# A change to a kernel

A Trainium2 kernel in raw Bass. Each change is traced through the code before it is run; then its result is given, and at the end why.

## The inputs

From the reference program:

~~~python
kernel_name = 'mk_cond_seq_d2_seqx_r8_9f6b7b'
~~~

The reference program's inputs, by name, type and shape:

~~~text
x: float32 [128, 32, 128]
cond_1024: float32 [128, 128]
L0_cond_Wqkv: float32 [128, 384]
L0_cond_bqkv: float32 [384]
L0_cond_Wproj: float32 [128, 128]
L0_cond_bproj: float32 [128]
L0_cond_W1: float32 [128, 512]
L0_cond_b1: float32 [512]
L0_cond_W2: float32 [512, 128]
L0_cond_b2: float32 [128]
L0_cond_Wt: float32 [128, 768]
L0_cond_bt: float32 [768]
L0_cond_g1: float32 [128]
L0_cond_be1: float32 [128]
L0_cond_g2: float32 [128]
L0_cond_be2: float32 [128]
L1_cond_norm1_w: float32 [128]
L1_cond_film1_w: float32 [128, 256]
L1_cond_film1_b: float32 [256]
L1_cond_q_w: float32 [128, 128]
L1_cond_q_b: float32 [128]
L1_cond_k_w: float32 [128, 128]
L1_cond_k_b: float32 [128]
L1_cond_v_w: float32 [128, 128]
L1_cond_v_b: float32 [128]
L1_cond_proj_w: float32 [128, 128]
L1_cond_proj_b: float32 [128]
L1_cond_norm2_w: float32 [128]
L1_cond_film2_w: float32 [128, 256]
L1_cond_film2_b: float32 [256]
L1_cond_mlp_w1: float32 [128, 512]
L1_cond_mlp_b1: float32 [512]
L1_cond_mlp_w2: float32 [512, 128]
L1_cond_mlp_b2: float32 [128]
~~~

## The kernel

This version passes the check below. Parts that the changes do not touch are left out, as marked.

~~~python
from contextlib import ExitStack
import concourse.bass as bass
from concourse import mybir
F32 = mybir.dt.float32
ALU = mybir.AluOpType
ACT = mybir.ActivationFunctionType
AX_X = mybir.AxisListType.X
P = 128
D = 128
NB = 128
L = 32
H, HD = 16, 8
FF = 512
NC = FF // P
TB = P // L
NT = NB * L // P
TG = 4
NG = NT // TG
GB = TG * TB
GN = TG * P
HQ = 4
VW = HD + 1
OW = H * VW
# ... lines 24 to 28 left out
W_AT, W_ALL = {}, 0
# ... lines 30 to 32 left out
C_NAMES = [("bt", 6), ("g1", 1), ("be1", 1), ("g2", 1), ("be2", 1), ("bq", 1), ("bk", 1), ("bv", 1), ("b1_0", NC),
           ("n1", 1), ("n2", 1), ("f1b", 2), ("f2b", 2), ("q1b", 1), ("k1b", 1), ("v1b", 1), ("b1_1", NC)]
C_AT, C_ALL = {}, 0
# ... lines 36 to 39 left out
def build(nc, x, cond, weights, columns, rows, out):
    with ExitStack() as ctx:
# ... lines 42 to 47 left out
        X = sb("X", [P, NT, D])
# ... lines 49 to 59 left out
        ident, mask, minus_half = (
            sb("ident", [P, P]), sb("mask", [P, P]), sb("minus_half", [P, TG]))
        kind = sb("kind", [P, 3, 4 * NG])
        stats, mv = sb("stats", [P, TG, 6]), sb("mv", [P, TG, 2])
        v_sb, mk, rstd, shift = (sb(n, [P, 2, TG]) for n in ("v_sb", "mk", "rstd", "shift"))
        sqm = sb("sqm", [P, TG])
        xhat = sb("xhat", [P, 2, GN])
        hA, h = sb("hA", [P, 2, GN]), sb("h", [P, 2, GN])
        Qs = sb("Qs", [P, 2, GN])
        Vs = sb("Vs", [P, 2, TG * OW])
# ... lines 70 to 75 left out
        PT = sb("PT", [P, TG, GN])
        rden, On, OTs = sb("rden", [P, 2, 2 * H]), sb("On", [P, 2, GN]), sb("OTs", [P, 2, GN])
        xg, yG, gb = sb("xg", [P, 2, GN]), sb("yG", [P, GN]), sb("gb", [P, GN])
        max1, nmax1 = sb("max1", [P, TG]), sb("nmax1", [P, 2, TG])
        den1, rden1 = sb("den1", [P, 2, TG]), sb("rden1", [P, TG])
        gT = Qx[:, :, :, :, :].rearrange("p v (n b) a t -> p v n (b a t)", n=NC)
        bank = [ctx.enter_context(nc.psum_tensor(f"bank{i}", [P, 512], F32)) for i in range(8)]
        hT_ps, y_ps = bank[0], bank[1]
        x_in = [sem(f"x_in{i}") for i in range(5)]
        cond_in, col_in, row_in, wt_in, wrest_in, wmlp_in = (sem(n) for n in ("cond_in", "col_in", "row_in", "wt_in", "wrest_in", "wmlp_in"))
# ... lines 86 to 92 left out
        stats_done, mv_done, v_ready, rstd_ready = sem("stats_done"), sem("mv_done"), sem("v_ready"), sem("rstd_ready")
        pool_chain, dve_chain = sem("pool_chain"), sem("dve_chain")
        xhat_ready, hT_ready, hA_ready, h_ready = (
            sem(n) for n in ("xhat_ready", "hT_ready", "hA_ready", "h_ready"))
# ... lines 97 to 102 left out
        s_copied = sem("s_copied")
        s_ready, smax_ready, st_ready, pt_ready, pv_done = (
            sem(n) for n in ("s_ready", "smax_ready", "st_ready", "pt_ready", "pv_done"))
        s_used = [sem(f"s_used{i}") for i in range(2)]
# ... lines 107 to 110 left out
        u_ready, g_ready = sem("u_ready"), sem("g_ready")
        out_done = sem("out_done")
        def w(name, i=0, n=D):
            at = W_AT[name][0] + i * n
            return W[:, at:at + n]
        def c(name, i=0):
            at = C_AT[name][0] + i
            return col[:, at:at + 1]
        def r(name):
            return row[:, R_NAMES.index(name), :]
        def by_tile(ap):
            return ap.rearrange("p (t d) -> p t d", t=TG)
        def by_seq(ap):
            return ap.rearrange("p (b t) -> p b t", t=L)
        def wait(eng, s, n):
            if not isinstance(n, int) or n > 0:
                eng.wait_ge(s, n)
        def group_steps(eng, step, first=1, turns=3):
            for g in range(first):
                step(g, g % 2)
            with eng.Fori(0, turns) as i:
                step(i * 2 + first, first % 2)
                step(i * 2 + first + 1, (first + 1) % 2)
            for g in range(first + 2 * turns, NG):
                step(g, g % 2)
        def known(g, low, high):
            return not isinstance(g, int) or low <= g < high
        def x_group(gg):
            if isinstance(gg, int):
                g = gg % NG
                return slice(g * TG, (g + 1) * TG)
            return bass.ds(((gg) % NG) * TG, TG)
        def x_tile(gg, t):
            if isinstance(gg, int):
                return slice((gg % NG) * TG + t, (gg % NG) * TG + t + 1)
            return bass.ds((gg % NG) * TG + t, 1)
        def seqs(gg):
            if isinstance(gg, int):
                return slice(gg * GB, (gg + 1) * GB)
            return bass.ds(gg * GB, GB)
        def one(gg):
            return slice(gg, gg + 1) if isinstance(gg, int) else bass.ds(gg, 1)
        block = ctx.enter_context(nc.Block())
        @block.sync
        def _(sp):
# ... lines 156 to 158 left out
            sp.dma_start(X[:, 0:TG, :], xv[:, 0:TG, :]).then_inc(x_in[0], 16)
            lo, hi = W_AT["Wt"][0], W_AT["Wproj"][0]
            sp.dma_start(W[:, lo:hi], weights[:, lo:hi]).then_inc(wt_in, 16)
            for g in range(1, 4):
                sp.dma_start(X[:, TG * g:TG * (g + 1), :], xv[:, TG * g:TG * (g + 1), :]).then_inc(x_in[g], 16)
            sp.dma_start(X[:, 4 * TG:, :], xv[:, 4 * TG:, :]).then_inc(x_in[4], 16)
            def spread_q(g, p):
                wait(sp, s_ready, 4 * g - 4)
# ... lines 167 to 169 left out
            def spread_v(g, p, k):
                sp.wait_ge(qkv_moved, 2 * g + 2)
                wait(sp, pv_done, 4 * g - 4)
                sp.dma_start(values_d[p].rearrange("(t x) w -> x t w", x=P),
                             Vs[:, p, :].rearrange("p (t w) -> p t w", t=TG)).then_inc(v_stored[p], 16)
# ... lines 175 to 187 left out
            def spread_gates(n, i, tiles):
                for b in range(TB):
                    sp.dma_start(gate[L * b:L * (b + 1), tiles, D * i:D * (i + 1)],
                                 src[b:b + 1, tiles, D * i:D * (i + 1)].broadcast_to([L, tiles.stop - tiles.start, D])).then_inc(gates_in[n], 16)
# ... lines 192 to 204 left out
            for g in range(NG):
                sp.wait_ge(x_updated, 3 * NG + 2 + g)
                sp.dma_start(ov[:, x_group(g), :], X[:, x_group(g), :]).then_inc(out_done, 16)
            sp.wait_ge(out_done, 16 * NG)
        @block.gpsimd
        def _(pool):
# ... lines 211 to 215 left out
            def power(gg, p):
                pool.wait_ge(v_ready, gg + 1)
                wait(pool, xhat_ready, gg - 1)
                pool.tensor_tensor(rstd[:, p, :], v_sb[:, p, :], minus_half[:, :], ALU.pow).then_inc(pool_chain, 1)
                pool.wait_ge(pool_chain, gg + 2)
                pool.tensor_tensor(shift[:, p, :], mk[:, p, :], rstd[:, p, :], ALU.mult).then_inc(rstd_ready, 1)
            def add_shift(gg, p, phase=0, g=-1):
                pool.wait_ge(hA_ready, gg + 1)
                if phase == 0:
                    wait(pool, qkv_ready, 3 * (g + 1))
                elif phase == 2:
                    pool.wait_ge(qkv1_ready, 3 * (g + 1))
                else:
                    pool.wait_ge(u_ready, NC * ((phase // 2) * NG + g + 1))
                pool.tensor_tensor(by_seq(h[:, p, :]), by_seq(hA[:, p, :]),
                                   B[:, seqs(gg)].unsqueeze(2).broadcast_to([P, GB, L]), ALU.add).then_inc(h_ready, 1)
            def subtract_max(g, t):
                tile = 4 * g + t
                pool.wait_ge(smax_ready, tile + 1)
                pool.tensor_tensor(by_seq(Ss[:, 1, :]), by_seq(Sc[:, :]),
                                   smax[:, 1, :].unsqueeze(2).broadcast_to([P, TB * HQ, L]),
                                   ALU.subtract).then_inc(s_used[1], 1)
            def keep(phase, g, p):
                gg = phase * NG + g
                bias = r(["bproj0", "b2_0", "bproj1", "b2_1"][phase]).unsqueeze(1).broadcast_to([P, TG, D])
                wait(pool, x_updated, gg)
                if phase < 2:
                    wait(pool, xg_ready, gg)
                    pool.tensor_tensor(by_tile(gb[:, :]), gate[:, x_group(g), D * phase:D * (phase + 1)], bias,
                                       ALU.mult).then_inc(gb_ready, 1)
                    pool.wait_ge(gb_ready, gg + 1)
                    pool.tensor_tensor(by_tile(xg[:, p, :]), by_tile(gb[:, :]), X[:, x_group(g), :],
                                       ALU.add).then_inc(xg_ready, 1)
                else:
                    pool.tensor_tensor(by_tile(xg[:, p, :]), X[:, x_group(g), :], bias, ALU.add).then_inc(xg_ready, 1)
            def add_gated(phase, g, p):
                gg = phase * NG + g
                pool.wait_ge(y_used, gg + 2)
                at = x_group(g) if isinstance(g, int) else bass.ds((gg + NG) % NG * TG, TG)
                pool.tensor_tensor(X[:, at, :], by_tile(yG[:, :]), by_tile(xg[:, p, :]), ALU.add).then_inc(x_updated, 1)
# ... lines 256 to 259 left out
            pool.wait_ge(ab_ready, 1)
            add_shift(0, 0)
            pool.memset(Vx[:, 1, :, :, :], 0.0).then_inc(zeros_ready, 1)
            add_shift(1, 1)
            power(2, 0)
            pool.memset(yG[:, :], 0.0).then_inc(x_updated, 1)
            subtract_max(0, 1)
            def attention0(g, p):
                add_shift(g + 2, p, 0, g)
                if known(g, 1, NG):
                    if p == 1:
                        pool.wait_ge(gates_in[1], 16 * TB)
                    keep(0, g, p)
                subtract_max(g, 3)
                power(g + 3, 1 - p)
                first = isinstance(g, int) and g == 0
                if not first:
                    add_gated(0, g - 1, 1 - p)
                if known(g, 0, NG - 1):
                    subtract_max(g + 1, 1)
                if first:
                    for i in range(5):
                        pool.wait_ge(x_in[i], 16)
# ... lines 283 to 290 stand in the diff
                add_shift(2 * NG + g + 2, p, 2, g)
            def mlp(phase):
                def step(g, p):
                    gg = phase * NG + g
                    first = isinstance(g, int) and g == 0
                    if phase == 1 or known(g, 0, 6):
                        add_shift(gg + 2, p, phase, g)
                    if phase == 1 or known(g, 0, 5):
                        power(gg + 3, 1 - p)
                    if phase == 1 and first:
                        pool.wait_ge(gates_in[2], 16 * TB)
                        add_gated(0, 7, 1)
                    elif phase == 1:
                        add_gated(1, g - 1, 1 - p)
                    keep(phase, g, p)
                return step
            group_steps(pool, attention0)
            group_steps(pool, mlp(1))
            group_steps(pool, attention1)
            group_steps(pool, mlp(3), turns=2)
        @block.vector
        def _(dve):
            links = [0]
# ... lines 314 to 329 left out
            link(dve.tensor_reduce(r_sums[:, :], ident[:, :].rearrange("p (n d) -> p n d", d=HD), AX_X, ALU.add))
            link(dve.tensor_reduce(r_mask[:, :], r_sums[:, :].rearrange("p (a r) -> p r a", a=HQ), AX_X, ALU.add))
            def row_stats(gg, tiles=range(TG)):
                for t in tiles:
                    last = dve.bn_stats(stats[:, t, :], X[:, x_tile(gg, t), :])
                if tiles[-1] == TG - 1:
                    last.then_inc(stats_done, 1)
            def aggregate(gg, p):
                for t in range(TG):
                    last = dve.bn_aggr(mv[:, t, :], stats[:, t, :])
                last.then_inc(mv_done, 1)
                dve.wait_ge(mv_done, gg + 1)
                wait(dve, rstd_ready, gg - 1)
                dve.scalar_tensor_tensor(out=sqm[:, :], in0=mv[:, :, 0], scalar=kind[:, 0, one(gg)], in1=mv[:, :, 0],
                                         op0=ALU.mult, op1=ALU.mult).then_inc(dve_chain, 1)
                dve.tensor_scalar(mk[:, p, :], mv[:, :, 0], kind[:, 1, one(gg)], None, ALU.mult)
                dve.wait_ge(dve_chain, gg + 1)
                dve.scalar_tensor_tensor(out=v_sb[:, p, :], in0=sqm[:, :], scalar=kind[:, 2, one(gg)], in1=mv[:, :, 1],
                                         op0=ALU.add, op1=ALU.add).then_inc(v_ready, 1)
            def modulate(gg, p, stats_of=None):
                if stats_of is not None:
                    dve.wait_ge(stats_done, stats_of + 1)
                dve.wait_ge(hT_ready, gg + 1)
# ... lines 353 to 359 stand in the diff
                    dve.reciprocal(rden1[:, :], den1[:, p, :]).then_inc(rden1_ready, 1)
                    dve.wait_ge(rden1_ready, g + 1)
                dve.wait_ge(y_ready, gg + 1)
                if phase < 2:
                    dve.wait_ge(x_updated, gg + 1)
                    dve.tensor_tensor(by_tile(yG[:, :]), by_tile(y_ps[:, :]), gate[:, x_group(g), D * phase:D * (phase + 1)],
                                      ALU.mult).then_inc(y_used, 1)
                elif phase == 2:
                    dve.wait_ge(xg_ready, gg + 1)
                    for t in range(TG):
                        last = dve.scalar_tensor_tensor(
                            out=X[:, x_tile(g, t), :], in0=y_ps[:, P * t:P * (t + 1)], scalar=rden1[:, t:t + 1],
                            in1=xg[:, p, P * t:P * (t + 1)], op0=ALU.mult, op1=ALU.add)
# ... lines 373 to 379 stand in the diff
                    dve.wait_ge(s_ready, 4 * g + t + 1)
                    S = bank[4]
                else:
                    dve.wait_ge(s_copied, 2 * g + t // 2 + 1)
                    S = Sc
                dve.tensor_reduce(smax[:, t % 2, :], by_seq(S[:, :]), AX_X, ALU.max).then_inc(smax_ready, 1)
            def subtract_max(g, t):
                dve.wait_ge(smax_ready, 4 * g + t + 1)
                dve.tensor_tensor(by_seq(Ss[:, 0, :]), by_seq(bank[4][:, :]),
                                  smax[:, 0, :].unsqueeze(2).broadcast_to([P, TB * HQ, L]),
                                  ALU.subtract).then_inc(s_used[0], 1)
            def turn(g, t):
                dve.wait_ge(s_used[t % 2], 2 * g + t // 2 + 1)
                wait(dve, pt_ready, 4 * g + t - 1)
                dve.transpose(St[:, t % 2, :], Ss[:, t % 2, :]).then_inc(st_ready, 1)
            def o_bank(half):
                return bank[6 + half][:, 0:2 * OW].rearrange("p (n w) -> p n w", w=VW)
            def invert_sums(g, half):
                dve.wait_ge(pv_done, 4 * g + 2 * half + 2)
                dve.reciprocal(rden[:, half, :].unsqueeze(2), o_bank(half)[:, :, HD:VW]).then_inc(rden_ready, 1)
            def normalise(g, p, half):
                dve.wait_ge(rden_ready, 2 * g + half + 1)
                if half == 0:
                    wait(dve, ot_ready, g - 1)
# ... lines 404 to 415 stand in the diff
                dve.wait_ge(x_in[gg], 16)
                row_stats(gg)
                dve.wait_ge(stats_done, gg + 1)
                aggregate(gg, gg % 2)
            dve.wait_ge(condT_ready, 1)
            dve.tensor_copy(cT[:, :], bank[1][:, 0:NB]).then_inc(ct_ready, 1)
            first_stats(0)
            dve.wait_ge(exp_c, 1)
            link(dve.tensor_scalar(sT[:, :], eT[:, :], 1.0, None, ALU.add))
            link(dve.reciprocal(eT[:, :], sT[:, :]))
            dve.tensor_tensor(sT[:, :], cT[:, :], eT[:, :], ALU.mult).then_inc(y_used, 1)
            dve.wait_ge(col_in, 16)
            for n, (name, i) in enumerate((("bt", 1), ("bt", 4), ("f1b", 0), ("f2b", 0))):
                dve.tensor_scalar(one_plus[:, n:n + 1], c(name, i), 1.0, None, ALU.add)
            link(dve.tensor_scalar(q_bias[:, :], c("bq"), SCALE0, None, ALU.mult))
            dve.wait_ge(x_in[1], 16)
            row_stats(1)
            def film0(phase, g_, be, sh):
                dve.wait_ge(film_ready, phase + 1)
                at = slice(phase * NB, (phase + 1) * NB)
                scale_ps = bank[6][:, (2 * phase + 1) * NB:(2 * phase + 2) * NB]
                shift_ps = bank[6][:, 2 * phase * NB:(2 * phase + 1) * NB]
                link(dve.tensor_scalar(t_mul[:, :], scale_ps, one_plus[:, phase:phase + 1], c(be), ALU.add, ALU.mult))
                dve.tensor_scalar(A[:, at], scale_ps, one_plus[:, phase:phase + 1], c(g_), ALU.add, ALU.mult)
                dve.scalar_tensor_tensor(out=B[:, at], in0=shift_ps, scalar=c("bt", sh), in1=t_mul[:, :],
                                         op0=ALU.add, op1=ALU.add).then_inc(ab_ready, 1)
            film0(0, "g1", "be1", 0)
            dve.tensor_scalar(k_bias[:, :], r_mask[:, :], c("bk"), None, ALU.mult).then_inc(bias_ready, 1)
            dve.wait_ge(ab_ready, 1)
            modulate(0, 0)
            dve.wait_ge(stats_done, 2)
            aggregate(1, 1)
# ... lines 448 to 452 left out
            dve.tensor_copy(bcol[:, 0, :], c("bv").broadcast_to([D, D]))
            dve.tensor_copy(bcol[:, 1, :], c("v1b").broadcast_to([D, D]))
# ... lines 455 to 459 left out
            for phase, (n_, f) in ((2, ("n1", "f1b")), (3, ("n2", "f2b"))):
                at = slice(phase * NB, (phase + 1) * NB)
                scale_ps = bank[7][:, (2 * phase - 4) * NB:(2 * phase - 3) * NB]
                shift_ps = bank[7][:, (2 * phase - 3) * NB:(2 * phase - 2) * NB]
                dve.tensor_scalar(A[:, at], scale_ps, one_plus[:, phase:phase + 1], c(n_), ALU.add, ALU.mult)
                last = dve.tensor_scalar(B[:, at], shift_ps, c(f, 1), None, ALU.add)
# ... lines 466 to 476 left out
            def attention0(g, p):
                first = isinstance(g, int) and g == 0
                modulate(g + 2, p)
                if not first:
# ... lines 481 to 483 left out
                if not first:
                    normalise(g - 1, 1 - p, 1)
                subtract_max(g, 2)
                row_stats(g + 3, (0, 1))
                turn(g, 2)
                row_stats(g + 3, (2, 3))
                dve.wait_ge(stats_done, g + 4)
                row_max(g, 3)
                aggregate(g + 3, 1 - p)
                invert_sums(g, 0)
                turn(g, 3)
                if known(g, 0, NG - 1):
                    row_max(g + 1, 0)
                normalise(g, p, 0)
                if known(g, 0, NG - 1):
                    subtract_max(g + 1, 0)
                if not first:
                    if p == 1:
                        dve.wait_ge(gates_in[1], 16 * TB)
                    update(0, g - 1, 1 - p)
                if known(g, 0, NG - 1):
                    turn(g + 1, 0)
                    row_max(g + 1, 1)
                if first:
                    dve.wait_ge(gates_in[0], 16 * TB)
            def mlp(phase):
                def step(g, p):
                    gg = phase * NG + g
                    if isinstance(g, int) and g == 0:
                        if phase == 1:
                            dve.wait_ge(gates_in[2], 16 * TB)
                            invert_sums(7, 1)
                            normalise(7, 1, 1)
                        else:
                            softmax1(7, 1)
                            update(2, 6, 0)
                    if phase < 3 or not isinstance(g, int) or g < 5:
                        row_stats(gg + 3)
                        modulate(gg + 2, p, gg + 3)
                        aggregate(gg + 3, 1 - p)
                    elif g < 6:
                        modulate(gg + 2, p)
                    if isinstance(g, int) and g == 0:
                        update(phase - 1, 7, 1)
                    else:
                        update(phase, g - 1, 1 - p)
# ... lines 530 to 549 stand in the diff
            lo, hi = W_AT["Wproj"][0], W_AT["W1_0"][0]
            act.dma_start(W[:, lo:hi], weights[:, lo:hi]).then_inc(wrest_in, 16)
            act.wait_ge(consts_ready, 1)
            act.activation(warm[:, :], minus_half[:, 0:1], ACT.Exp)
            act.wait_ge(ct_ready, 1)
            act.activation(eT[:, :], cT[:, :], ACT.Exp, scale=-1.0).then_inc(exp_c, 1)
            act.dma_start(row[:, :, :], rows.unsqueeze(0).broadcast_to([P, len(R_NAMES), D])).then_inc(row_in, 16)
            def apply(gg, p):
                act.wait_ge(rstd_ready, gg + 1)
                wait(act, hT_ready, gg - 1)
                for t in range(TG):
                    last = act.activation(xhat[:, p, P * t:P * (t + 1)], X[:, x_tile(gg, t), :], ACT.Identity,
                                          bias=shift[:, p, t:t + 1], scale=rstd[:, p, t:t + 1])
                last.then_inc(xhat_ready, 1)
            def move_q(g, p, k):
                act.wait_ge(qkv_ready, 3 * g + 1)
                wait(act, q_spread[p], 16 * HQ * k)
                act.activation(Qs[:, p, :], bank[2][:, :], ACT.Identity, bias=q_bias[:, :], scale=SCALE0).then_inc(qkv_moved, 1)
            def move_k(g, p, copies=range(HQ)):
                act.wait_ge(qkv_ready, 3 * g + 2)
                wait(act, s_ready, 4 * g - 4)
                for q in copies:
                    last = act.activation(Kx[:, p, q, :], bank[3][:, :], ACT.Identity, bias=k_bias[:, q:q + 1],
                                          scale=r_mask[:, q:q + 1])
                    last.then_inc(kx_ready, 1)
            def move_v(g, p, k):
                act.wait_ge(qkv_ready, 3 * g + 3)
                wait(act, v_stored[p], 16 * k)
                vs = Vs[:, p, :].rearrange("p (n w) -> p n w", w=VW)
                act.activation(vs[:, :, 0:HD], bank[2][:, :].rearrange("p (n d) -> p n d", d=HD),
                               ACT.Copy).then_inc(qkv_moved, 1)
            def exps(g, t):
                tile = 4 * g + t
                act.wait_ge(st_ready, tile + 1)
                wait(act, pv_done, tile - 3)
                act.activation(PT[:, t, :], St[:, t % 2, :], ACT.Exp).then_inc(pt_ready, 1)
            def copy_scores(g, t):
                act.wait_ge(s_ready, 4 * g + t + 1)
                wait(act, s_used[1], 2 * g + t // 2)
                act.activation(Sc[:, :], bank[5][:, :], ACT.Copy).then_inc(s_copied, 1)
            def move_o(g, p):
                act.wait_ge(ot_ready, g + 1)
                act.activation(OTs[:, p, :], bank[1][:, :], ACT.Copy).then_inc(ot_moved, 1)
            def gelus(m, p):
                for n in range(NC):
                    act.wait_ge(u_ready, NC * m + n + 1)
                    bias = c("b1_0" if m_layer[0] == 0 else "b1_1", n)
                    act.activation(gT[:, p, n, :], bank[2 + n][:, :], ACT.Gelu, bias=bias).then_inc(g_ready, 1)
            m_layer = [0]
            apply(0, 0)
            apply(1, 1)
            act.wait_ge(bias_ready, 1)
            act.dma_start(W[:, hi:], weights[:, hi:]).then_inc(wmlp_in, 16)
# ... lines 603 to 605 left out
            apply(2, 0)
# ... lines 607 to 609 left out
            def attention0(g, p, k):
                first = isinstance(g, int) and g == 0
                if known(g, 0, NG - 1):
                    move_k(g + 1, 1 - p, (0, 1))
                exps(g, 1)
                if known(g, 0, NG - 1):
                    move_k(g + 1, 1 - p, (2, 3))
                copy_scores(g, 3)
                exps(g, 2)
                if known(g, 0, NG - 1):
                    move_v(g + 1, 1 - p, k if p == 0 else k + 1)
                if not first:
                    move_o(g - 1, 1 - p)
                exps(g, 3)
                apply(g + 3, 1 - p)
                if known(g, 0, NG - 1):
                    copy_scores(g + 1, 1)
                    exps(g + 1, 0)
                if known(g, 0, NG - 2):
                    move_q(g + 2, p, k + 1)
            attention0(0, 0, 0)
            with act.Fori(0, 2) as i:
                attention0(i * 2 + 1, 1, i)
                attention0(i * 2 + 2, 0, i + 1)
            for g in range(5, NG):
                attention0(g, g % 2, g // 2)
            def mlp(phase):
# ... lines 637 to 650 stand in the diff
            def exps1(g, p):
                act.wait_ge(sm1_ready, g + 1)
                act.wait_ge(x_updated, 2 * NG + g)
                for t in range(TG):
                    last = act.activation(St[:, p, P * t:P * (t + 1)], Ss[:, p, P * t:P * (t + 1)], ACT.Exp,
                                          scale=SCALE1, bias=nmax1[:, p, t:t + 1], accum_out=den1[:, p, t:t + 1])
                last.then_inc(p1_ready, 1)
            def move_p1(g, p):
                act.wait_ge(p1T_ready, g + 1)
                act.activation(PT[:, p, :], bank[6][:, :], ACT.Copy).then_inc(p1T_moved, 1)
            def move_qkv1(g, p, which):
                act.wait_ge(qkv1_ready, 3 * g + which + 1)
                if which == 0:
                    act.activation(Qs[:, p, :], bank[2][:, :], ACT.Identity, bias=c("q1b")).then_inc(qkv1_moved, 1)
                elif which == 1:
                    act.activation(Kx[:, p, 0, :], bank[3][:, :], ACT.Identity, bias=c("k1b")).then_inc(qkv1_moved, 1)
                else:
                    act.activation(Vs[:, p, 0:GN], bank[4][:, :], ACT.Copy).then_inc(qkv1_moved, 1)
            def attention1(g, p):
                first = isinstance(g, int) and g == 0
                if not first:
                    exps1(g - 1, 1 - p)
                move_qkv1(g, p, 0)
                move_qkv1(g, p, 1)
# ... lines 675 to 681 stand in the diff
        @block.tensor
        def _(pe):
            pe.wait_ge(consts_ready, 1)
            pe.wait_ge(cond_in, 16)
            pe.transpose(bank[1][:, 0:NB], c_tok[:, :], ident[:, :]).then_inc(condT_ready, 1)
            def rows_T(gg, p):
                pe.wait_ge(xhat_ready, gg + 1)
                wait(pe, hA_ready, gg)
                for t in range(TG):
                    last = pe.transpose(hT_ps[:, P * t:P * (t + 1)], xhat[:, p, P * t:P * (t + 1)], ident[:, :])
                last.then_inc(hT_ready, 1)
            pe.wait_ge(y_used, 1)
            pe.wait_ge(wt_in, 16)
            for n, i in enumerate((0, 1)):
                last = pe.matmul(bank[6][:, n * NB:(n + 1) * NB], w("Wt", i), sT[:, :], start=True, stop=True)
            last.then_inc(film_ready, 1)
            rows_T(0, 0)
            pe.wait_ge(ab_ready, 1)
            for n, i in enumerate((3, 4)):
                pe.matmul(bank[6][:, (n + 2) * NB:(n + 3) * NB], w("Wt", i), sT[:, :], start=True, stop=True)
            for n, i in enumerate((2, 5)):
                last = pe.matmul(bank[4][:, n * D:(n + 1) * D], sT[:, :], w("Wt", i), start=True, stop=True)
# ... lines 704 to 709 stand in the diff
                pe.matmul(bank[2][:, :], w("Wqkv", 0), h[:, p, :], start=True, stop=True).then_inc(qkv_ready, 1)
            def keys0(g, p):
                wait(pe, kx_ready, HQ * g)
                pe.matmul(bank[3][:, :], w("Wqkv", 1), h[:, p, :], start=True, stop=True).then_inc(qkv_ready, 1)
            def values0(g, p):
                pe.wait_ge(qkv_moved, 2 * g + 1)
                for t in range(TG):
                    last = pe.matmul(bank[2][:, P * t:P * (t + 1)], h[:, p, P * t:P * (t + 1)], w("Wqkv", 2),
                                     start=True, stop=True)
                last.then_inc(qkv_ready, 1)
            def scores0(g, p, t):
                tile = 4 * g + t
                if t % 2 == 0:
                    wait(pe, s_used[0], 2 * g + t // 2)
                else:
                    wait(pe, s_copied, 2 * g + t // 2)
                for b in range(TB):
                    at = P * t + L * b
                    last = pe.matmul(bank[4 + t % 2][:, P * b:P * (b + 1)], Qx[:, p, TB * t + b, :, :].rearrange("p a t -> p (a t)"), Kx[:, p, :, at:at + L],
                                     start=True, stop=True)
                last.then_inc(s_ready, 1)
            def weigh0(g, p, t):
                tile = 4 * g + t
                pe.wait_ge(pt_ready, tile + 1)
                if t % 2 == 0:
                    wait(pe, o_used, 2 * g - 1 + t // 2)
                for q in range(HQ):
                    for b in range(TB):
                        at = (t % 2) * OW + q * HQ * VW
                        last = pe.matmul(bank[6 + t // 2][L * b:L * (b + 1), at:at + HQ * VW],
# ... lines 740 to 742 left out
            def output_T(g, p):
                pe.wait_ge(o_used, 2 * g + 2)
                pe.wait_ge(y_used, g + 1)
                for t in range(TG):
                    last = pe.transpose(bank[1][:, P * t:P * (t + 1)], On[:, p, P * t:P * (t + 1)], ident[:, :])
                last.then_inc(ot_ready, 1)
            def project0(g, p):
                pe.wait_ge(ot_moved, g + 1)
                for t in range(TG):
                    last = pe.matmul(y_ps[:, P * t:P * (t + 1)], OTs[:, p, P * t:P * (t + 1)], w("Wproj"),
# ... lines 753 to 764 left out
            pe.matmul(bank[5][:, 2 * D:3 * D], bcol[:, 0, :], w("Wproj"), start=True, stop=True)
            pe.matmul(bank[5][:, 3 * D:4 * D], bcol[:, 1, :], w("proj1"), start=True, stop=True).then_inc(fold_ready, 1)
            pe.wait_ge(q_spread[0], 16 * HQ)
            pe.wait_ge(kx_ready, HQ)
            scores0(0, 0, 0)
            queries0(1, 1)
            pe.wait_ge(rows_ready, 1)
            scores0(0, 0, 1)
            def attention0(g, p, k):
                first = isinstance(g, int) and g == 0
                rows_T(g + 2, p)
                scores0(g, p, 2)
                if known(g, 0, NG - 1):
                    keys0(g + 1, 1 - p)
                pe.wait_ge(v_spread[p], 16 * HQ * (k + 1))
                weigh0(g, p, 0)
                scores0(g, p, 3)
                if known(g, 0, NG - 1):
                    values0(g + 1, 1 - p)
                if not first:
                    output_T(g - 1, 1 - p)
                weigh0(g, p, 1)
                if known(g, 0, NG - 1):
# ... lines 788 to 793 stand in the diff
                    scores0(g + 1, 1 - p, 1)
                if known(g, 0, NG - 2):
                    queries0(g + 2, p)
                weigh0(g, p, 2)
                weigh0(g, p, 3)
            attention0(0, 0, 0)
            with pe.Fori(0, 2) as i:
                attention0(i * 2 + 1, 1, i)
# ... lines 802 to 824 stand in the diff
                pe.wait_ge(h_ready, 2 * NG + g + 1)
                wait(pe, qkv1_moved, 3 * g)
                pe.matmul(bank[2][:, :], w("q1"), h[:, p, :], start=True, stop=True).then_inc(qkv1_ready, 1)
                pe.matmul(bank[3][:, :], w("k1"), h[:, p, :], start=True, stop=True).then_inc(qkv1_ready, 1)
                for t in range(TG):
                    last = pe.matmul(bank[4][:, P * t:P * (t + 1)], h[:, p, P * t:P * (t + 1)], wvp[:, :],
                                     start=True, stop=True)
                last.then_inc(qkv1_ready, 1)
            def scores1(g, p):
                pe.wait_ge(qkv1_moved, 3 * g + 2)
                wait(pe, s1_masked, g)
                for t in range(TG):
                    at = slice(P * t, P * (t + 1))
                    last = pe.matmul(bank[7][:, at], Qs[:, p, at], Kx[:, p, 0, at], start=True, stop=True)
                last.then_inc(s1_ready, 1)
            def probs_T(g, p):
                pe.wait_ge(p1_ready, g + 1)
                for t in range(TG):
                    last = pe.transpose(bank[6][:, P * t:P * (t + 1)], St[:, p, P * t:P * (t + 1)], ident[:, :])
                last.then_inc(p1T_ready, 1)
            def values1(g, p):
                pe.wait_ge(p1T_moved, g + 1)
                pe.wait_ge(x_updated, 2 * NG + g + 1)
                for t in range(TG):
                    at = slice(P * t, P * (t + 1))
                    last = pe.matmul(y_ps[:, at], PT[:, p, at], Vs[:, p, at], start=True, stop=True)
                last.then_inc(y_ready, 1)
            def mlp(phase):
                def step(g, p):
                    gg = phase * NG + g
# ... lines 855 to 865 stand in the diff
                        down(phase, g - 1, 1 - p)
                    elif phase == 1:
                        project0(7, 1)
                    else:
# ... lines 870 to 891 stand in the diff
           L1_cond_v_w, L1_cond_v_b, L1_cond_proj_w, L1_cond_proj_b, L1_cond_norm2_w, L1_cond_film2_w,
           L1_cond_film2_b, L1_cond_mlp_w1, L1_cond_mlp_b1, L1_cond_mlp_w2, L1_cond_mlp_b2):
    import numpy as np
    import concourse.bacc as bacc
    from concourse.bass_utils import run_bass_kernel_spmd
    def by_a(m):
        return m.reshape(m.shape[:-1] + (HQ, HQ, HD)).swapaxes(-3, -2).reshape(m.shape)
    def chunks(m):
        return m.reshape(-1, P, m.shape[-1]).swapaxes(0, 1).reshape(P, -1)
    wqkv = np.asarray(L0_cond_Wqkv).reshape(D, 3, D)
    bqkv = np.asarray(L0_cond_bqkv).reshape(3, D)
    bt = np.asarray(L0_cond_bt).reshape(6, D)
    ws = {"Wt": L0_cond_Wt, "film1": L1_cond_film1_w, "film2": L1_cond_film2_w, "Wproj": L0_cond_Wproj,
          "v1": L1_cond_v_w, "proj1": L1_cond_proj_w, "Wqkv": by_a(wqkv).reshape(D, 3 * D), "W1_0": L0_cond_W1,
          "W2_0": chunks(np.asarray(L0_cond_W2)), "q1": L1_cond_q_w, "k1": L1_cond_k_w, "W1_1": L1_cond_mlp_w1,
          "W2_1": chunks(np.asarray(L1_cond_mlp_w2))}
    cs = {"bt": bt, "g1": L0_cond_g1, "be1": L0_cond_be1, "g2": L0_cond_g2, "be2": L0_cond_be2, "bq": by_a(bqkv[0]),
          "bk": by_a(bqkv[1]), "bv": bqkv[2], "b1_0": L0_cond_b1, "n1": L1_cond_norm1_w, "n2": L1_cond_norm2_w,
          "f1b": L1_cond_film1_b, "f2b": L1_cond_film2_b, "q1b": L1_cond_q_b, "k1b": L1_cond_k_b, "v1b": L1_cond_v_b,
          "b1_1": L1_cond_mlp_b1}
    rs = {"gate0": bt[2], "gate1": bt[5], "bproj0": L0_cond_bproj, "b2_0": L0_cond_b2, "bproj1": L1_cond_proj_b,
          "b2_1": L1_cond_mlp_b2}
# ... lines 914 to 926 left out
~~~

## The check

Each version is built for the chip and then run in the instruction-level simulator with its race detector on. The run must end, and the outputs must be finite and agree with the reference within bounds. A version can fail by a data race, a semaphore race, a deadlock, NaN or inf, wrong values, a read of memory that it has not written, or a refusal by the build. The simulator fills memory that was never written with NaN and refuses most reads of bytes that still belong to an earlier tile. The race detector takes semaphore waits and drains, with what follows from them, as order. Queue order serves between TensorE's matmuls and transposes, except in the row-tile case below; on another engine it does not order a compute instruction's write after an earlier compute instruction's read, whatever the distance. It also counts as data races, when nothing orders them, two engines on one PSUM bank and 32-partition quadrant, reads included; two matmuls from different row tiles of one tiling mode into one bank and quadrant; and two Pool instructions in which different Q7 cores both read or both write the same 16 partitions, the cores being counted from each operand's start partition. A wait on an engine's compute instruction covers its earlier compute instructions. Most reads of SBUF or PSUM bytes last written under another tensor's name are refused, padding included.

## Change 1, to the kernel above

~~~diff
--- before.py
+++ after.py
@@ -283,8 +283,15 @@
                     pool.wait_ge(gates_in[0], 16 * TB)
                     pool.wait_ge(rows_ready, 1)
                     keep(0, g, p)
+            def scale_rows(gg, p):
+                pool.wait_ge(rstd_ready, gg + 1)
+                pool.wait_ge(hT_ready, gg - 1)
+                at = x_group(gg % NG) if isinstance(gg, int) else bass.ds(gg % NG * TG, TG)
+                pool.tensor_tensor(by_tile(xhat[:, p, :]), X[:, at, :],
+                                   rstd[:, p, :].unsqueeze(2).broadcast_to([P, TG, D]), ALU.mult).then_inc(xhat_ready, 1)
             def attention1(g, p):
                 power(2 * NG + g + 3, 1 - p)
+                scale_rows(2 * NG + g + 3, 1 - p)
                 if isinstance(g, int) and g == 0:
                     add_gated(1, 7, 1)
                 keep(2, g, p)
@@ -353,7 +360,7 @@
                 wait(dve, h_ready, gg - 1)
                 dve.tensor_tensor(by_seq(hA[:, p, :]), by_seq(hT_ps[:, :]),
                                   A[:, seqs(gg)].unsqueeze(2).broadcast_to([P, GB, L]), ALU.mult).then_inc(hA_ready, 1)
-            def update(phase, g, p):
+            def update(phase, g, p, y=y_ps):
                 gg = phase * NG + g
                 if phase == 2:
                     dve.wait_ge(p1_ready, g + 1)
@@ -373,7 +380,7 @@
                     last.then_inc(x_updated, 1)
                 else:
                     dve.wait_ge(xg_ready, gg + 1)
-                    dve.tensor_tensor(X[:, x_group(g), :], by_tile(y_ps[:, :]), by_tile(xg[:, p, :]),
+                    dve.tensor_tensor(X[:, x_group(g), :], by_tile(y[:, :]), by_tile(xg[:, p, :]),
                                       ALU.add).then_inc(x_updated, 1)
             def row_max(g, t):
                 if t % 2 == 0:
@@ -404,12 +411,17 @@
                 dve.tensor_tensor(On[:, p, 2 * P * half:2 * P * (half + 1)].rearrange("p (n d) -> p n d", d=HD),
                                   o_bank(half)[:, :, 0:HD], rden[:, half, :].unsqueeze(2).broadcast_to([P, 2 * H, HD]),
                                   ALU.mult).then_inc(o_used, 1)
-            def softmax1(g, p):
+            def softmax1(g, p, stats_of=None):
                 dve.wait_ge(s1_ready, g + 1)
                 dve.tensor_tensor(by_tile(Ss[:, p, :]), by_tile(bank[7][:, :]),
                                   mask[:, :].unsqueeze(1).broadcast_to([P, TG, P]), ALU.add).then_inc(s1_masked, 1)
+                if stats_of is not None:
+                    row_stats(stats_of, (0, 1))
                 dve.wait_ge(s1_masked, g + 1)
                 dve.tensor_reduce(max1[:, :], by_tile(Ss[:, p, :]), AX_X, ALU.max).then_inc(max1_ready, 1)
+                if stats_of is not None:
+                    row_stats(stats_of, (2, 3))
+                    dve.wait_ge(stats_done, stats_of + 1)
                 dve.wait_ge(max1_ready, g + 1)
                 dve.tensor_scalar(nmax1[:, p, :], max1[:, :], -SCALE1, None, ALU.mult).then_inc(sm1_ready, 1)
             def first_stats(gg):
@@ -530,20 +542,21 @@
                 return step
             def attention1(g, p):
                 if known(g, 1, NG):
-                    softmax1(g - 1, 1 - p)
-                row_stats(2 * NG + g + 3)
-                dve.wait_ge(stats_done, 2 * NG + g + 4)
+                    softmax1(g - 1, 1 - p, 2 * NG + g + 3)
+                else:
+                    row_stats(2 * NG + g + 3)
+                    dve.wait_ge(stats_done, 2 * NG + g + 4)
+                aggregate(2 * NG + g + 3, 1 - p)
                 if isinstance(g, int) and g == 0:
                     update(1, 7, 1)
                 if known(g, 2, NG):
                     update(2, g - 2, p)
-                aggregate(2 * NG + g + 3, 1 - p)
                 modulate(2 * NG + g + 2, p)
             group_steps(dve, attention0)
             group_steps(dve, mlp(1))
             group_steps(dve, attention1, first=2)
             group_steps(dve, mlp(3), turns=2)
-            update(3, 7, 1)
+            update(3, 7, 1, bank[7])
         @block.scalar
         def _(act):
             act.dma_start(col[:, :], columns).then_inc(col_in, 16)
@@ -637,14 +650,13 @@
                 def step(g, p):
                     m_layer[0] = phase // 2
                     m = (phase // 2) * NG + g
-                    if isinstance(g, int) and g == 0 and phase == 3:
+                    first = isinstance(g, int) and g == 0
+                    if first and phase == 3:
                         exps1(7, 1)
+                        move_p1(7, 1)
                     gelus(m, p)
-                    if isinstance(g, int) and g == 0:
-                        if phase == 1:
-                            move_o(7, 1)
-                        else:
-                            move_p1(7, 1)
+                    if first and phase == 1:
+                        move_o(7, 1)
                     if phase < 3 or not isinstance(g, int) or g < 5:
                         apply(phase * NG + g + 3, 1 - p)
                 return step
@@ -675,7 +687,6 @@
                 move_qkv1(g, p, 2)
                 if not first:
                     move_p1(g - 1, 1 - p)
-                apply(2 * NG + g + 3, 1 - p)
             group_steps(act, mlp(1))
             group_steps(act, attention1, first=2)
             group_steps(act, mlp(3), turns=2)
@@ -704,6 +715,13 @@
             last.then_inc(film_ready, 1)
             pe.wait_ge(wrest_in, 16)
             pe.transpose(bank[5][:, 0:D], w("v1"), ident[:, :]).then_inc(fold_ready, 1)
+            def up(phase, g, p, chunks=range(NC)):
+                m = (phase // 2) * NG + g
+                pe.wait_ge(h_ready, phase * NG + g + 1)
+                for n in chunks:
+                    wait(pe, g_ready, NC * (m - 1) + n + 1)
+                    last = pe.matmul(bank[2 + n][:, :], w(f"W1_{phase // 2}", n), h[:, p, :], start=True, stop=True)
+                    last.then_inc(u_ready, 1)
             def queries0(g, p):
                 pe.wait_ge(h_ready, g + 1)
                 wait(pe, qkv_moved, 2 * g)
@@ -788,6 +806,11 @@
                     pe.wait_ge(q_spread[1 - p], 16 * HQ * ((k if p == 0 else k + 1) + 1))
                     pe.wait_ge(kx_ready, HQ * (g + 2))
                     scores0(g + 1, 1 - p, 0)
+                if not known(g, 0, NG - 1):
+                    pe.wait_ge(s_copied, 2 * NG)
+                    pe.wait_ge(s_used[0], 2 * NG)
+                    pe.wait_ge(wmlp_in, 16)
+                    up(1, 0, 0)
                 if not first:
                     project0(g - 1, 1 - p)
                 if known(g, 0, NG - 1):
@@ -802,23 +825,16 @@
                 attention0(i * 2 + 2, 0, i + 1)
             for g in range(5, NG):
                 attention0(g, g % 2, g // 2)
-            def up(phase, g, p):
-                m = (phase // 2) * NG + g
-                pe.wait_ge(h_ready, phase * NG + g + 1)
-                for n in range(NC):
-                    wait(pe, g_ready, NC * (m - 1) + n + 1)
-                    last = pe.matmul(bank[2 + n][:, :], w(f"W1_{phase // 2}", n), h[:, p, :], start=True, stop=True)
-                    last.then_inc(u_ready, 1)
-            def down(phase, g, p):
+            def down(phase, g, p, y=y_ps):
                 gg, m = phase * NG + g, (phase // 2) * NG + g
                 pe.wait_ge(g_ready, NC * (m + 1))
                 if phase == 1:
                     pe.wait_ge(y_used, gg + 1)
-                else:
+                elif y is y_ps:
                     pe.wait_ge(x_updated, gg + 1)
                 for t in range(TG):
                     for n in range(NC):
-                        last = pe.matmul(y_ps[:, P * t:P * (t + 1)], gT[:, p, n, P * t:P * (t + 1)],
+                        last = pe.matmul(y[:, P * t:P * (t + 1)], gT[:, p, n, P * t:P * (t + 1)],
                                          w(f"W2_{phase // 2}", n), start=(n == 0), stop=(n == NC - 1))
                 last.then_inc(y_ready, 1)
             def qkv1(g, p):
@@ -855,11 +871,14 @@
                     first = isinstance(g, int) and g == 0
                     if first and phase == 3:
                         values1(6, 0)
-                    up(phase, g, p)
                     if first and phase == 1:
                         output_T(7, 1)
-                    if first and phase == 3:
+                    elif first:
+                        up(phase, g, p, (0, 1, 2))
                         probs_T(7, 1)
+                        up(phase, g, p, (3,))
+                    else:
+                        up(phase, g, p)
                     if phase < 3 or not isinstance(g, int) or g < 6:
                         rows_T(gg + 2, p)
                     if not first:
@@ -870,22 +889,22 @@
                         values1(7, 1)
                 return step
             def attention1(g, p):
-                if isinstance(g, int) and g == 0:
-                    down(1, 7, 1)
+                first = isinstance(g, int) and g == 0
+                if first:
+                    pe.wait_ge(g_ready, NC * NG)
                 if known(g, 2, NG):
                     values1(g - 2, p)
                 qkv1(g, p)
+                if first:
+                    down(1, 7, 1)
                 rows_T(2 * NG + g + 2, p)
                 if known(g, 1, NG):
                     probs_T(g - 1, 1 - p)
                 scores1(g, p)
-            pe.wait_ge(s_copied, 2 * NG)
-            pe.wait_ge(s_used[0], 2 * NG)
-            pe.wait_ge(wmlp_in, 16)
             group_steps(pe, mlp(1))
             group_steps(pe, attention1, first=2)
             group_steps(pe, mlp(3), turns=2)
-            down(3, 7, 1)
+            down(3, 7, 1, bank[7])
 def kernel(x, cond_1024, L0_cond_Wqkv, L0_cond_bqkv, L0_cond_Wproj, L0_cond_bproj, L0_cond_W1, L0_cond_b1,
            L0_cond_W2, L0_cond_b2, L0_cond_Wt, L0_cond_bt, L0_cond_g1, L0_cond_be1, L0_cond_g2, L0_cond_be2,
            L1_cond_norm1_w, L1_cond_film1_w, L1_cond_film1_b, L1_cond_q_w, L1_cond_q_b, L1_cond_k_w, L1_cond_k_b,
~~~

### Trace

1. Hunks in order.
- Pool gains `scale_rows`: it reads `X` and `rstd`, writes `xhat`, increments `xhat_ready`, and is called in `attention1` for gg 19 to 26.
- DVE `update` gains a `y` operand.
- `softmax1` takes `row_stats` and a `stats_done` wait inside it.
- DVE `attention1` runs `aggregate` before the updates, and the last update reads `bank[7]`.
- ACT `mlp` moves `move_p1(7, 1)` ahead of `gelus`; ACT `attention1` loses `apply(2 * NG + g + 3, 1 - p)`.
- PE `up` moves earlier and gains `chunks`; `up(1, 0, 0)` is issued in `attention0(7)` on banks 2 to 5.
- PE `down` gains `y`. In `attention1(0)`, `down(1, 7, 1)` moves after `qkv1`, behind a `g_ready` wait. The last `down` goes to `bank[7]`.

2. Values of `scale_rows`. `apply` computed `X*rstd + shift`; the new one drops `shift`. `shift = mk*rstd` and `mk = mean*kind[1]`. The layer 1 norms have weights and no centring bias, so `kind[1]` is plausibly 0 there. The lines filling `kind` are left out, so this is not counted as a fault.

3. Legality and slices. `xhat`, `X` and `rstd` are all SBUF fp32, so Pool touches no PSUM. `gg % NG * TG` parses as `(gg % NG) * TG`. For gg = 19 it gives tiles 12 to 15; for gg = 24 it gives 0 to 3. Both are right.

4. Is `rstd` visible to the Pool instruction? `pool.wait_ge(rstd_ready, gg + 1)` waits on the `shift` multiply, which follows the `pow`. `xhat[:, p]` was last read by `rows_T(gg-2)`, and `hT_ready >= gg - 1` covers that read.

5. Is `X` final when gg = 24 is scaled? Group 0 is written by `update(2, 0)` in DVE step 2. Step 3's `update(2, 1)` waits `y_ready >= 18`. That comes from `values1(1)`, which waits `x_updated >= 18`, the count that `update(2, 0)` reaches (1 + 16 + 1). `row_stats(24)` in step 5 follows, and Pool reaches it through `v_ready`. Ordered.

6. `xhat_ready` now has two incrementing engines. ACT's last apply before the hand-over is `apply(18, ...)` in `mlp(1)` step 7 (8 + 7 + 3 = 18). It should bring the count from 18 to 19. Pool's `scale_rows(19)` in `attention1(0)` should bring it from 19 to 20. Is ACT's increment ordered before Pool's?
- Direct waits of `scale_rows(19)`: `rstd_ready >= 20` and `hT_ready >= 18`. The second is `rows_T(17)` in PE `mlp(1)` step 7, which needs `xhat_ready >= 18`, thus only `apply(17)`.
- `power(19)` waits `v_ready >= 20` and `xhat_ready >= 18`. Again only `apply(17)`.
- `v_ready` 20 is DVE `aggregate(19)`, behind `row_stats(19)`, `stats_done >= 20` and `rstd_ready >= 18`. The DVE work before it is step 7: `modulate(17)` (`hT_ready >= 18`), `aggregate(18)` and `update(1, 6)` (`y_ready >= 15`, thus `down(1, 6)`, `g_ready >= 28`). None reaches past `gelus(6)` and `apply(17)` on ACT.
- Pool's own step 7: `add_shift(17)` waits `u_ready >= 32`, which is `up(1, 7)`. `power(18)` waits `xhat_ready >= 17`. `add_gated(1, 6)` waits `y_used >= 16`, from `update(1, 6)`. `keep(1, 7)` waits `x_updated >= 15`.

7. ACT meanwhile runs `gelus(7)` and then `apply(18)`. Their inputs are `u_ready` up to 32, `rstd_ready >= 19` and `hT_ready >= 17`. `rstd_ready` orders `power(18)` before `apply(18)` but says nothing against Pool's later `scale_rows(19)`. No wait puts `apply(18)` first.

8. Consequence. PE `rows_T(18)` waits `xhat_ready >= 19`. Either `apply(18)` or `scale_rows(19)` can supply the 19th increment. If Pool's comes first, PE reads `xhat[:, 0]` before ACT has filled it. PE's new `g_ready >= 32` covers `gelus(7)` only, and `apply(18)` follows that on ACT.

9. The other hand-over. `apply(27)` in ACT `mlp(3)` step 0 waits `rstd_ready >= 28`, the Pool multiply of `power(27)`, which comes after `scale_rows(26)` on Pool. A wait on it covers the earlier Pool instruction, so this end is ordered.

10. `aggregate` moved up. Its overwrite of `mv` follows reads in `aggregate(gg-1)`. The `stats_done >= gg + 1` wait, in `softmax1` or the else branch, sits on a later DVE instruction and covers them. `rstd_ready >= gg - 1` is supplied by Pool two steps back, so there is no cycle.

11. Early `up(1, 0, 0)`. `known` is false only for g = 7.
- Bank 2: the read by `move_v(7)` is behind the `v_spread` wait of that step.
- Bank 3: `kx_ready >= 32` was waited in step 6.
- Bank 4: `s_used[0] >= 16` covers it.
- Bank 5: `s_copied >= 16` covers it.
- `h_ready >= 9` is `add_shift(8)` in Pool step 6, so there is no deadlock.

12. Final `bank[7]`. It was last read by `softmax1(7)` in DVE `mlp(3)` step 0. `down(3, 7)` waits `g_ready >= 64`, behind `h_ready` and the DVE `modulate` calls that come after it. `update(3, 7)` waits `y_ready`. Clean.

13. `down(1, 7)` after `qkv1(0)`. `qkv1` rewrites banks 2 to 4 that `gelus(7)` read; `g_ready >= 32` comes first. DVE `update(1, 7)` waits for `y_ready`, and `qkv1(0)` needs only `h_ready >= 17`, from the previous Pool step. No cycle.

14. Weighing. The one fault found is the unordered pair of `xhat_ready` increments at the ACT-to-Pool hand-over. It is a property of the wait graph, so it should not depend on timing. The same spot also implies an `xhat` data race, but the ambiguous wait is its root and should be named first. A semaphore race is forecast.

Verdict before the run: it fails with a semaphore race (chance of passing: 10 in 100).

### Result

The version failed with a semaphore race.

~~~text
SemaphoreRace: Pool (I-597) increments semaphore 134:xhat_ready from 19 to 20 and is not ordered after PE (I-4013)'s wait for it >= 19, which can be met by Activation (I-2738) (incremented it to 19) and also by this update: on hardware the wait may pass after either.
~~~

## Trying a fix

Step 6 found it: Pool I-597 is `scale_rows(19)` taking `xhat_ready` from 19 to 20, Activation I-2738 is `apply(18)`, PE I-4013 is in `rows_T(18)`. The repair must put `apply(18)` before Pool's increment; a count wait inside `scale_rows` does so.

~~~diff
--- before.py
+++ after.py
@@ -287,4 +287,5 @@
                 pool.wait_ge(rstd_ready, gg + 1)
                 pool.wait_ge(hT_ready, gg - 1)
+                pool.wait_ge(xhat_ready, gg)
                 at = x_group(gg % NG) if isinstance(gg, int) else bass.ds(gg % NG * TG, TG)
                 pool.tensor_tensor(by_tile(xhat[:, p, :]), X[:, at, :],
~~~

Before Pool's first increment only Activation supplies the count, so `xhat_ready >= 19` needs `apply(18)`; later turns wait for Pool's own previous increment. `apply(18)` needs `power(18)`, `rows_T(16)` and the `gelus(7)` inputs, none behind `scale_rows(19)`, so no cycle shows. The remaining risk is a second fault in the moved `down`, `up` or `aggregate` calls that the first message hid. Chance of passing: 85 in 100.

The patched version passed the check.

The run confirms that the added `xhat_ready >= gg` wait removes the race and causes no deadlock; the patched version was not run on a chip. It cures the fault: `scale_rows(19)` now follows `apply(18)`. For gg = 20 to 26 it adds no order, as the `rstd_ready` wait already covers Pool's previous `scale_rows`. Given up is the overlap of `scale_rows(19)`, and Pool's work queued behind it, with `apply(18)`. No other place needs mending.

## Why change 1 failed

The message applies this rule: an increment that a `>=` wait did not count, but that could meet it in place of one it counted, must be ordered after that wait, or after the increments it counted. The patch uses the second form. Before the change ACT made every increment, in its queue order.

A chip could be harmed: the Trainium skill's overview page has engines synchronise only through semaphores, so PE could transpose `xhat[:, 0]` before ACT fills it.

The trace in hindsight. The forecast was right, by the real cause. Step 6 decided it, with steps 7 and 8.

Step 13 is false in "`h_ready >= 17`, from the previous Pool step": the 17th increment is `add_shift(16)`, in `mlp(1)` step 6, while the step before `attention1(0)` is step 7. Its verdict stands.

Step 9 holds: `apply(27)` follows `scale_rows(26)`, which is enough for PE's wait for >= 27, and the patched version passed with no added wait there.

Step 2 guessed at `kind`, whose filling is left out; the pass of the patched version settles the dropped `shift` for the simulator. Step 11's bank 2 closure leans on partly omitted spread lines.

To carry over. When a change moves a semaphore's increments from one engine to another, check at each hand-over that the new engine's first increment is ordered after the old engine's last one, or after the consumer's wait for it, not just after an earlier count.
